# A change to a kernel

A Trainium2 kernel in raw Bass. Each change is traced through the code before it is run; then its result is given, and at the end why.

## The inputs

The reference program's inputs, by name, type and shape:

~~~text
x: float32 [6250, 256]
src: int32 [100000]
dst: int32 [100000]
edge_attr_20: float32 [100000, 20]
L0_gnn_Wf1: float32 [20, 256]
L0_gnn_bf1: float32 [256]
L0_gnn_Wf2: float32 [256, 256]
L0_gnn_bf2: float32 [256]
L0_gnn_Wu1: float32 [256, 256]
L0_gnn_bu1: float32 [256]
L0_gnn_Wu2: float32 [256, 256]
L0_gnn_bu2: float32 [256]
L0_gnn_gamma: float32 [256]
L0_gnn_beta: float32 [256]
L0_mix_Wqkv: float32 [256, 768]
L0_mix_Wproj: float32 [256, 256]
L0_mix_bproj: float32 [256]
L0_mix_ln_g: float32 [256]
L0_mix_ln_b: float32 [256]
L0_mix_Wg1: float32 [256, 64]
L0_mix_bg1: float32 [64]
L0_mix_Wg2: float32 [64, 256]
L0_mix_bg2: float32 [256]
L0_ffn_W_fx: float32 [256, 512]
L0_ffn_b_fx: float32 [512]
L0_ffn_W_x: float32 [256, 512]
L0_ffn_b_x: float32 [512]
L0_ffn_W_slice: float32 [64, 64]
L0_ffn_b_slice: float32 [64]
L0_ffn_W_q: float32 [64, 64]
L0_ffn_W_k: float32 [64, 64]
L0_ffn_W_v: float32 [64, 64]
L0_ffn_W_out: float32 [512, 256]
L0_ffn_b_out: float32 [256]
L0_ffn_temperature: float32 [1, 8, 1, 1]
~~~

## The kernel

This version passes the check below. Parts that the changes do not touch are left out, as marked.

~~~python
from contextlib import ExitStack
import concourse.bass as bass
from concourse import mybir
from concourse.alu_op_type import AluOpType as ALU
F32 = mybir.dt.float32
F32R = mybir.dt.float32r
I32 = mybir.dt.int32
ACT = mybir.ActivationFunctionType
X = mybir.AxisListType.X
ds = bass.ds
P = 128
NODES, C = 6250, 256
CB = C // P
NT = -(-NODES // P)
TAIL = NODES - (NT - 1) * P
NPAD = NT * P
GT = 7
NG = NT // GT
GC = GT * P
HC = GC // 2
# ... lines 21 to 24 left out
EPAD = NCH * EC
TRASH = NODES
PAD_SRC = NODES + P
# ... lines 28 to 30 left out
WINDOWED = 2
# ... lines 32 to 34 left out
FH, FD, FG = 8, 64, 64
HG = FH * FG
HGB = HG // P
EPS = 1e-5
BIAS_ROWS = 33
# ... lines 40 to 54 left out
def combine_moments(nc, dve, m, t0, n, step, base):
# ... lines 56 to 59 left out
    nc.vector.tensor_tensor(d, half(1), half(4), ALU.subtract).then_inc(step, 1)
# ... lines 61 to 69 left out
def clear_table(eng, g, k):
    flat = g.sums_dram[k].rearrange("(p r) c -> p (r c)", p=P)
    width = g.zeros.shape[1]
    for n in range(CLEARS):
        eng.dma_start(flat[:, n * width:(n + 1) * width], g.zeros).then_inc(g.table_clear[k], 16)
def first_layernorm(nc, sem, sb, g):
# ... lines 76 to 91 left out
    weights_in = sem("a_weights_in")
# ... lines 93 to 97 left out
    with nc.Block() as block:
        @block.sync
        def _(sp):
            for k, (t0, n) in enumerate(parts[:-1]):
                sp.dma_start(x[:, t0:t0 + n, :], split_rows(g.x_dram, t0, n)).then_inc(x_in[k], 16)
            sp.wait_ge(tail_clear, 1)
            sp.dma_start(x[0:TAIL, NT - 1, :], g.x_dram[(NT - 1) * P:NODES, :]).then_inc(x_in[last], 16)
            for k, (t0, n) in enumerate(parts):
                sp.wait_ge(xn_ready, t0 + n)
                sp.dma_start(split_rows(g.xn_dram, t0, n), xn[:, t0:t0 + n, :]).then_inc(xn_out, 16)
            sp.wait_ge(xn_out, 16 * len(parts))
        @block.gpsimd
        def _(pool):
            nc.gpsimd.memset(g.zeros, 0.0).then_inc(zero_ready, 1)
            nc.gpsimd.memset(g.ident[:], 0.0).then_inc(filled, 1)
            nc.gpsimd.memset(g.earlier[:], 1.0).then_inc(filled, 1)
            pool.wait_ge(filled, 2)
            nc.gpsimd.affine_select(out=g.ident[:], in_=g.ident[:], compare_op=ALU.not_equal, fill=1.0,
                                    base=0, pattern=[[-1, P]], channel_multiplier=1)
            nc.gpsimd.affine_select(out=g.earlier[:], in_=g.earlier[:], compare_op=ALU.is_gt, fill=0.0,
                                    base=0, pattern=[[-1, P]], channel_multiplier=1)
            nc.gpsimd.iota(g.trash_i[:], pattern=[[0, 1]], base=TRASH, channel_multiplier=1)
        @block.scalar
        def _(act):
            with nc.allow_non_contiguous_dma(reason="bias columns: a few hundred elements"):
                for t, src in g.weights:
                    act.dma_start(t[:], src).then_inc(weights_in, 16)
            act.wait_ge(bias_clear, len(g.biases))
            for whole, _, row in g.biases:
                for k in (0, BIAS_ROWS - 1):
                    act.dma_start(whole[k:k + 1, :], row).then_inc(bias_in, 16)
            act.wait_ge(zero_ready, 1)
            clear_table(act, g, 0)
            for k in range(len(parts)):
                t0, n = parts[k]
                act.wait_ge(var_ready, k + 1)
                nc.scalar.activation(m.rstd[:, t0:t0 + n], m.rstd[:, t0:t0 + n], ACT.Sqrt).then_inc(std_ready, 1)
            act.wait_ge(weights_in, 16 * len(g.weights))
        @block.vector
        def _(dve):
            nc.vector.memset(x[:, NT - 1, :], 0.0).then_inc(tail_clear, 1)
            for whole, _, _ in g.biases:
                nc.vector.memset(whole[:], 0.0).then_inc(bias_clear, 1)
            nc.vector.memset(ones_f[:], 1.0).then_inc(ones_filled, 1)
            dve.wait_ge(ones_filled, 1)
            nc.vector.tensor_copy(g.ones2[:], ones_f[:])
            def gather_stats(k):
                t0, n = parts[k]
                dve.wait_ge(x_in[k], 16)
                for t in range(t0, t0 + n):
                    nc.vector.bn_stats(m.raw[:, t, :], x[:, t, :]).then_inc(stats, 1)
                dve.wait_ge(stats, t0 + n)
                combine_moments(nc, dve, m, t0, n, step, MOMENT_STEPS * k)
                dve.wait_ge(step, MOMENT_STEPS * (k + 1))
                dve.sem_inc(var_ready, 1)
            def normalise(k):
                t0, n = parts[k]
                dve.wait_ge(std_ready, k + 1)
                nc.vector.reciprocal(m.rstd[:, t0:t0 + n], m.rstd[:, t0:t0 + n]).then_inc(rstd_ready, 1)
                dve.wait_ge(rstd_ready, k + 1)
                for t in range(t0, t0 + n):
                    nc.vector.tensor_scalar(xn[:, t, :], x[:, t, :], m.mean[:, t:t + 1],
                                            m.rstd[:, t:t + 1], ALU.subtract, ALU.mult).then_inc(xn_ready, 1)
            for k in range(len(parts)):
                gather_stats(k)
                if k:
                    normalise(k - 1)
            normalise(last)
            dve.wait_ge(bias_in, 32 * len(g.biases))
            for k, (whole, halves, _) in enumerate(g.biases):
                low = slice(BIAS_ROWS - 1, BIAS_ROWS)
                nc.vector.tensor_copy(halves[:], whole[:]).then_inc(halved, 1)
                dve.wait_ge(halved, k + 1)
                nc.vector.tensor_tensor(halves[low, :], whole[low, :], halves[low, :].bitcast(F32), ALU.subtract)
# ... lines 172 to 197 left out
    g.wu1 = sb("wu1", [P, CB, C], F32)
    g.wu2 = sb("wu2", [P, CB, C], F32)
    g.bu1 = sb("bu1", [P, CB], F32)
# ... lines 201 to 229 left out
def messages_and_attention(nc, sem, sb, g):
    HE = EC // 2
# ... lines 232 to 247 left out
    spread = sb("spread", [P, WINDOWED, P], F32)
# ... lines 249 to 252 left out
    hidT = sb("hidT", [P, 2, CB, HE], F32)
# ... lines 254 to 266 left out
    hps = [g.ps[0], g.ps[1]]
# ... lines 268 to 278 left out
    hid_made = sem("e_hid_made")
    hid_ready = sem("e_hid_ready")
# ... lines 281 to 352 left out
    with nc.Block() as block:
        @block.sync
        def _(sp):
# ... lines 356 to 389 left out
            def gram(s, slot):
                if slot == 0:
                    if is_first(s):
                        sp.wait_ge(t_made, T_SCORES + 4 * NG)
# ... lines 394 to 408 left out
            def output(s, slot):
# ... lines 410 to 416 left out
                if slot == 12 and not (isinstance(s, int) and s == NG - 1):
# ... lines 418 to 426 left out
            store_res(NG - 1)
            sp.wait_ge(res_out, 16 * NG)
        @block.gpsimd
        def _(pool):
# ... lines 431 to 492 left out
        @block.tensor
        def _(pe):
            T = nc.tensor
            def hidden(i, p, h):
                c = 2 * i + p
                pe.wait_ge(attr_ready, 2 * c + h + 1)
                for f in range(CB):
                    if not (is_first(c) and h == 0):
                        pe.wait_ge(hid_ready, 2 * (2 * c + h) - 1 + f)
                    mm = T.matmul(hps[f][:], wf1_parts[:, ds(f * P, P)], attr_parts[:, h, :], start=True, stop=True)
                mm.then_inc(hid_made, 1)
            def filt(i, p, j):
                c = 2 * i + p
                h = j // 2
                if j % 2 == 0:
                    pe.wait_ge(hid_ready, 4 * c + 2 * h + 2)
                if not (is_first(c) and j < 2):
                    pe.wait_ge(msg_ready, PAIRS * c + j - 1)
                for t in range(2):
                    out = fps[j % 2][:, ds(t * C, C)]
                    T.matmul(out, g.ones2[:], g.bf2[:], start=True, stop=False)
                    for f in range(CB):
                        mm = T.matmul(out, hidT[:, h, f, ds((2 * (j % 2) + t) * P, P)], g.wf2[:, f, :],
                                      start=False, stop=f == CB - 1)
                mm.then_inc(filt_made, 1)
            def merge(i, p, j):
# ... lines 519 to 528 left out
                for t in range(2):
                    for k, half in enumerate((msg_high, msg_low)):
# ... lines 531 to 533 left out
            def spread_rows(c):
# ... lines 535 to 538 left out
                for k in range(WINDOWED):
                    mm = T.matmul(sps[:, ds(k * C, C)], spread[:, k, :], window[:, k, :], start=True, stop=True)
# ... lines 541 to 566 left out
            def k_product(s, j):
                h, f = j // CB, j % CB
                for b in range(CB):
                    mm = T.matmul(bankK[:, 0:HC], g.wqkv[:, b, ds(C + f * P, P)],
                                  g.xT[:, b, ds(s * GC + h * HC, HC)], start=b == 0, stop=b == CB - 1)
                mm.then_inc(k_made, 1)
            def scores(s, slot):
                if slot < 4:
# ... lines 575 to 577 left out
                    tiles = pair_tiles(slot)
                    turn_rows(bankT, xn[:, tiles[0]:tiles[-1] + 1, :], len(tiles)).then_inc(t_made, 1)
# ... lines 580 to 584 left out
                if isinstance(s, int) and s == NG - 1 and slot == 10:
# ... lines 586 to 590 left out
            def gram(s, slot):
# ... lines 592 to 603 left out
                if GRAM_SLOT < slot <= GRAM_SLOT + GT:
                    t = slot - GRAM_SLOT - 1
                    if t == 0:
                        pe.wait_ge(stage_in, 16 * (NG + s + 1))
                    pe.wait_ge(node_ready, GT * s + t + 1)
                    rows = rows_of(s * GT + t)
                    for b in range(CB):
                        mm = T.matmul(bankG[:, ds(b * C, C)], xn[0:rows, t, ds(b * P, P)], e_node[0:rows, t % 2, :],
                                      start=is_first(s) and t == 0 and b == 0,
                                      stop=isinstance(s, int) and s == NG - 1 and t == GT - 1 and b == CB - 1,
# ... lines 614 to 631 left out
            def output(s, slot):
# ... lines 633 to 642 left out
                if 5 <= slot < 7:
# ... lines 644 to 646 left out
                    for b in range(CB):
                        mm = T.matmul(bankK[0:GH, 0:HC], g.wg1f[:, b, :], turnedT[:, b, ds(h * HC, HC)],
                                      start=b == 0, stop=b == CB - 1)
                    mm.then_inc(k_made, 1)
                if 7 <= slot < 11:
# ... lines 652 to 654 left out
                    T.matmul(bankK[:, 0:HC], g.wg2[:, ds(f * P, P)], hid[:, ds(h * HC, HC)],
                             start=True, stop=True).then_inc(k_made, 1)
                if 8 <= slot < 12:
# ... lines 658 to 660 left out
                    for b in range(CB):
                        mm = T.matmul(bankT[:, 0:HC], g.wqm[:, b, ds(f * P, P)],
                                      g.xT[:, b, ds(s * GC + h * HC, HC)], start=b == 0, stop=b == CB - 1)
                    mm.then_inc(t_made, 1)
                if slot >= 12:
# ... lines 666 to 668 left out
                    for n, t in enumerate(pair_tiles(k)):
# ... lines 670 to 687 left out
        @block.scalar
        def _(act):
            A = nc.scalar
            def silu(i, p, h):
                c = 2 * i + p
                act.wait_ge(hid_made, 2 * c + h + 1)
                if not is_first(c):
                    act.wait_ge(filt_made, PAIRS * (c - 1) + 2 * h + 2)
                for f in range(CB):
                    A.activation(hidT[:, h, f, :], hps[f][:], ACT.Silu, bias=g.bf1[:, f:f + 1]).then_inc(hid_ready, 1)
            def copy_sums(i, p, j):
                c = 2 * i + p
                act.wait_ge(sum_made, PAIRS * c + j + 1)
                if not is_first(i):
                    for k in range(TABLES):
                        act.wait_ge(added[k], 16 * PER * (c - 1))
                A.activation(summed[p][:, ds(2 * j, 2), :], sps[:].rearrange("p (t c) -> p t c", c=C),
                             ACT.Copy).then_inc(sum_ready, 1)
            def high_attr(i, p, h):
                c = 2 * i + p
                act.wait_ge(attr_in[h], 48 * (c + 1))
                if not is_first(c):
                    act.wait_ge(hid_made, 2 * (c - 1) + h + 1)
                A.activation(attr_parts[:, h, :], attr[:, h, :], ACT.Copy).then_inc(attr_rounded, 1)
            def high_half(i, p, j):
                c = 2 * i + p
                act.wait_ge(msg_ready, PAIRS * c + j + 1)
                A.activation(msg_high[:, j % 2, :, :], msg[:, j % 2, :, :], ACT.Copy).then_inc(high_ready, 1)
            def copy_rows(c, p):
# ... lines 717 to 719 left out
                A.activation(gathered[p][:, ds(ET - WINDOWED, WINDOWED), :],
                             sps[:].rearrange("p (t c) -> p t c", c=C), ACT.Copy).then_inc(spread_out, 1)
            def chunk(i, p, last, work):
                if not is_first(2 * i + p):
                    copy_sums(i + p - 1, 1 - p, 3)
# ... lines 725 to 728 left out
                copy_sums(i, p, 0)
# ... lines 730 to 733 left out
                copy_sums(i, p, 1)
# ... lines 735 to 740 left out
                copy_sums(i, p, 2)
# ... lines 742 to 745 left out
            def copy_turned(dst, c0, n):
                A.activation(dst[:, :, ds(c0, n * P)].rearrange("p f (t n) -> p f t n", n=P),
                             bankT[:, 0:n * C].rearrange("p (t f n) -> p f t n", f=CB, n=P),
                             ACT.Copy).then_inc(t_free, 1)
            def scores(s, slot):
                if slot < 4:
                    act.wait_ge(t_made, T_SCORES + 4 * s + slot + 1)
                    copy_turned(g.xT, s * GC + slot * 2 * P, len(pair_tiles(slot)))
                if isinstance(s, int) and s == NG - 1 and slot == 14:
                    act.wait_ge(var_ready, 1)
                    A.activation(m.rstd[:], m.rstd[:], ACT.Sqrt).then_inc(std_ready, 1)
            def gram(s, slot):
                if slot in EXP_SLOTS:
                    j = EXP_SLOTS.index(slot)
                    h, f = j // CB, j % CB
                    n = tail_cols(s, h) if isinstance(s, int) and s == NG - 1 else HC
# ... lines 762 to 765 left out
                    A.activation(turnedT[:, f, ds(h * HC, n)], bankK[:, 0:n], ACT.Exp, bias=g.neg_k_max[:, f:f + 1],
                                 accum_out=g.k_sum[:, f, ds(2 * s + h, 1)]).then_inc(k_free, 1)
            def output(s, slot):
# ... lines 769 to 774 left out
                if 5 <= slot < 7:
                    h = slot - 5
                    act.wait_ge(k_made, k0 + h + 1)
                    A.activation(hid[:, ds(h * HC, HC)], bankK[0:GH, 0:HC], ACT.Gelu,
                                 bias=g.bg1f[:, 0:1]).then_inc(k_free, 1)
                if 7 <= slot < 11:
# ... lines 781 to 783 left out
                    A.activation(gate[:, f, ds(h * HC, HC)], bankK[:, 0:HC], ACT.Sigmoid,
                                 bias=g.bg2[:, f:f + 1]).then_inc(k_free, 1)
# ... lines 786 to 800 left out
            copy_sums(NCH // 2 - 1, 1, 3)
        @block.vector
        def _(dve):
            V = nc.vector
            def low_attr(i, p, h):
                c = 2 * i + p
                dve.wait_ge(attr_rounded, 2 * c + h + 1)
                V.tensor_tensor(attr_parts[64:SPAN, h, :], attr[64:SPAN, h, :],
                                attr_parts[64:SPAN, h, :].bitcast(F32), ALU.subtract).then_inc(attr_ready, 1)
# ... lines 810 to 814 left out
            def indicate(c):
# ... lines 816 to 818 left out
                for k in range(WINDOWED):
                    op = V.tensor_scalar(spread[:, k, :], dst_row[:, ds(k * P, P)],
                                         window_row[:, ds(WINDOWED * c + k, 1)], None, ALU.is_equal)
                op.then_inc(spread_ready, 1)
            def low_half(i, p, j):
                c = 2 * i + p
                dve.wait_ge(high_ready, PAIRS * c + j + 1)
                V.tensor_tensor(msg_low[:, j % 2, :, :], msg[:, j % 2, :, :], msg_high[:, j % 2, :, :].bitcast(F32),
                                ALU.subtract).then_inc(low_ready, 1)
# ... lines 828 to 883 left out
            def scores(s, slot):
# ... lines 885 to 889 left out
                if 5 <= slot < 9:
                    j = slot - 5
                    h, f = j // CB, j % CB
                    n = tail_cols(s, h) if isinstance(s, int) and s == NG - 1 else HC
                    dve.wait_ge(k_made, K_SCORES + 4 * s + j + 1)
                    V.tensor_reduce(g.k_max[:, f, ds(2 * s + h, 1)], bankK[:, 0:n], X, ALU.max).then_inc(k_free, 1)
                if not (isinstance(s, int) and s == NG - 1):
                    return
                if slot == 9:
                    dve.wait_ge(k_free, 1 + 4 * NG)
# ... lines 900 to 951 left out
            def output(s, slot):
# ... lines 953 to 957 left out
                if slot < 4:
                    if slot == 0:
                        dve.wait_ge(stage_in, 16 * (2 * NG + s + 1))
                    before = t0 + slot - 1 if slot >= 2 else t0 - T_OUT_PER + slot + 3
                    dve.wait_ge(t_made, before)
                    for n, t in enumerate(pair_tiles(slot)):
                        op = V.tensor_scalar(xhat[:, slot % 2, n, :], xn[:, t, :], m.mean[:, ds(s * GT + t, 1)],
                                             m.rstd[:, ds(s * GT + t, 1)], ALU.subtract, ALU.mult)
                    op.then_inc(xhat_ready, 1)
                if 4 <= slot < 8:
                    k = slot - 4
                    if k == 0:
                        dve.wait_ge(x_in, 16 * (s + 1) + (16 if isinstance(s, int) and s == NG - 1 else 0))
                    tiles = pair_tiles(k)
                    here = slice(tiles[0], tiles[-1] + 1)
                    V.tensor_tensor(res[:, here, :], res[:, here, :], xn[:, here, :], ALU.add).then_inc(presum_ready, 1)
                if 8 <= slot < 12:
# ... lines 975 to 978 left out
                    cols = gate[:, f, ds(h * HC, HC)]
                    V.tensor_tensor(cols, bankT[:, 0:HC], cols, ALU.mult).then_inc(t_free, 1)
                if slot >= 12:
                    k = slot - 12
                    tiles = pair_tiles(k)
                    here = slice(tiles[0], tiles[-1] + 1)
                    dve.wait_ge(presum_ready, 4 * s + k + 1)
                    dve.wait_ge(k_made, k0 + 6 + k + 1)
                    V.tensor_tensor(res[:, here, :], bankK[:, 0:len(tiles) * C].rearrange("p (t c) -> p t c", c=C),
# ... lines 988 to 1002 left out
            V.tensor_scalar(to_trash[:], src_f[:], trash_f[:, 0:1], -1.0, ALU.subtract, ALU.mult).then_inc(cols_ready, 1)
# ... lines 1004 to 1011 left out
            V.tensor_tensor(extremes[:, 1, :], extremes[:, 1, :], extremes[:, 0, :], ALU.subtract).then_inc(win_step, 1)
# ... lines 1013 to 1015 left out
            V.tensor_tensor(wf1_parts[32:64, :], wf1_raw[32:64, :], wf1_parts[32:64, :].bitcast(F32),
                            ALU.subtract).then_inc(wf1_ready, 1)
# ... lines 1018 to 1021 left out
            V.tensor_reduce(widest[:], ends_all[0:1, 1, :], X, ALU.max).then_inc(win_step, 1)
            V.tensor_scalar(window_row[:], ends_all[:, 0, :], trash_f[:, 0:1], float(-TRASH), ALU.add,
                            ALU.add).then_inc(win_step, 1)
            dve.wait_ge(win_step, 8)
            V.tensor_scalar(wide_i[:], widest[:], float(P), None, ALU.is_ge).then_inc(win_step, 1)
            for t in range(ET):
                equal(0, 0, t)
            indicate(0)
            out_rows(0, 0)
            along(dve, chunk, scores, gram, output)
def update_nodes(nc, sem, sb, g):
    w = g.w
    wx_t = sb("wx_t", [FD, FH, C], F32)
    w_slice = sb("w_slice", [FD, FG], F32)
    b_x = sb("b_x", [FD, FH], F32)
    b_slice = sb("b_slice", [1, FG], F32)
# ... lines 1038 to 1046 stand in the diff
    row_stats = sem("u_row_stats")
    step = sem("u_step")
    root = sem("u_root")
    slice_in = sem("u_slice_in")
    m = g.mom
    parts_in = [sem(f"u_parts_in{p}") for p in range(2)]
    weights = update_weights(sb, g)
    weights_in = sem("u_weights_in")
    res_in = sem("u_res_in")
    agg_ready = sem("u_agg_ready")
    turned = sem("u_turned")
    turn_copied = sem("u_turn_copied")
    hid_made = sem("u_hid_made")
    hid_ready = sem("u_hid_ready")
    h_made = sem("u_h_made")
    h_ready = sem("u_h_ready")
    stats = sem("u_stats")
    chain = sem("u_chain")
    norm_ready = sem("u_norm_ready")
# ... lines 1066 to 1079 stand in the diff
    bps = [g.ps[6], g.ps[7]]
    FOLD_BIAS = 7
    heads = lambda ap: ap.rearrange("p (h n) -> p h n", h=FH)
    wide = lambda ap, n: ap.unsqueeze(2).to_broadcast([n, FH, FG])
    with nc.Block() as block:
        @block.sync
        def _(sp):
# ... lines 1087 to 1092 stand in the diff
        @block.tensor
        def _(pe):
            for s in range(NG):
# ... lines 1096 to 1121 stand in the diff
            pe.wait_ge(hid_ready, 4 * NG)
            for b in range(CB):
                for h in range(FH):
                    nc.tensor.matmul(g.ps[b][:, ds(h * FG, FG)], wx_t[:, h, ds(b * P, P)], w_slice[:],
                                     start=True, stop=True)
            for h in range(FH):
                mm = nc.tensor.matmul(g.ps[2][0:1, ds(h * FG, FG)], b_x[:, h:h + 1], w_slice[:], start=True, stop=True)
            mm.then_inc(folded, 1)
            pe.wait_ge(fold, FOLD_BIAS)
            nc.tensor.matmul(g.ps[3][0:BIAS_ROWS, :], ends[:], bias[:], start=True, stop=True).then_inc(folded, 1)
            for s in range(NG):
                pe.wait_ge(norm_ready, CB * (s + 1))
                for k in range(4):
                    if 4 * s + k >= 2:
                        pe.wait_ge(back_ready, 4 * s + k - 1)
                    for t in range(2 * k, min(2 * k + 2, GT)):
                        for f in range(CB):
                            mm = nc.tensor.transpose(bps[k % 2][:, ds((t % 2 * CB + f) * P, P)],
                                                     hT[:, f, ds(s * GC + t * P, P)], g.ident[:])
                    mm.then_inc(back_made, 1)
        @block.scalar
        def _(act):
            with nc.allow_non_contiguous_dma(reason="bias columns: a few hundred elements"):
                for t, src in weights:
                    act.dma_start(t[:], src).then_inc(weights_in, 16)
                act.dma_start(wx_t[:], w["ffn_W_xT"]).then_inc(slice_in, 16)
                act.dma_start(w_slice[:], w["ffn_W_slice"]).then_inc(slice_in, 16)
                act.dma_start(b_x[:], w["ffn_b_x"].rearrange("(h d) -> d h", h=FH)).then_inc(slice_in, 16)
                act.dma_start(b_slice[:], as_row(w["ffn_b_slice"])).then_inc(slice_in, 16)
                act.dma_start(temp[:], w["ffn_temperature"].rearrange("a h b c -> (a b c) h").to_broadcast([P, FH]))\
                  .then_inc(slice_in, 16)
            for s in range(NG):
                for k in range(4):
                    n = 2 if k < 3 else 1
                    act.wait_ge(turned, 4 * s + k + 1)
# ... lines 1157 to 1172 stand in the diff
            for s in range(NG):
                for f in range(CB):
                    cols = hT[:, f, ds(s * GC, GC)]
                    nc.scalar.activation(cols, cols, ACT.Identity, bias=shift[:, f:f + 1],
# ... lines 1177 to 1184 stand in the diff
                nc.vector.tensor_tensor(heads(bias[:]), heads(g.ps[2][0:1, :]),
                                        b_slice[:].unsqueeze(1).to_broadcast([1, FH, FG]), ALU.add).then_inc(fold, 1)
                dve.wait_ge(fold, 6)
                nc.vector.tensor_tensor(heads(bias[:]), heads(bias[:]), wide(inv_temp[0:1, :], 1),
                                        ALU.mult).then_inc(fold, 1)
                for b in range(CB):
# ... lines 1191 to 1203 stand in the diff
                                        ALU.subtract)
            def gather_sums(s):
                dve.wait_ge(parts_in[s % 2], 32 * (s // 2 + 1))
                a, b = part[s % 2]
# ... lines 1208 to 1213 stand in the diff
                nc.vector.memset(ends[:, k:k + 1], 1.0).then_inc(fold, 1)
            dve.wait_ge(slice_in, 80)
            nc.vector.tensor_scalar(temp[:], temp[:], 0.1, 5.0, ALU.max, ALU.min).then_inc(fold, 1)
            dve.wait_ge(fold, 4)
            nc.vector.reciprocal(inv_temp[:], temp[:]).then_inc(fold, 1)
# ... lines 1219 to 1224 stand in the diff
                    nc.vector.tensor_scalar(hT[:, f, ds(s * GC + h * HC, HC)], hps[f][:, 0:HC],
                                            g.bu2[:, f:f + 1], None, ALU.add).then_inc(h_ready, 1)
                    dve.wait_ge(h_ready, 4 * s + j + 1)
                    n = HC if s < NG - 1 else tail_cols(s, h)
                    nc.vector.bn_stats(raw[:, f, 2 * s + h, :],
                                       hT[:, f, ds(s * GC + h * HC, n)]).then_inc(stats, 1)
            dve.wait_ge(stats, 4 * NG)
            for f in range(CB):
                nc.vector.bn_aggr(mv[:, f, :], raw[:, f, :, :]).then_inc(chain, 1)
            dve.wait_ge(chain, 2)
            nc.vector.tensor_scalar(sd[:], mv[:, :, 1], EPS, None, ALU.add).then_inc(chain, 1)
            fold_slices()
            dve.wait_ge(chain, 4)
            nc.vector.reciprocal(sd[:], sd[:]).then_inc(chain, 1)
            dve.wait_ge(chain, 5)
# ... lines 1240 to 1243 left out
            nc.vector.tensor_tensor(shift[:], g.beta[:], shift[:], ALU.subtract).then_inc(chain, 1)
            dve.wait_ge(res_in, 16)
            for s in range(NG):
# ... lines 1247 to 1259 left out
def slice_tokens(nc, sem, sb, g):
# ... lines 1261 to 1284 left out
    ex = [sb(f"ex_{p}", [P, HG], F32) for p in range(RING)]
    wh = [sb(f"wh_{p}", [P, HG], F32R) for p in range(2)]
    wl = [sb(f"wl_{p}", [P, HG], F32R) for p in range(2)]
# ... lines 1288 to 1310 left out
    with nc.Block() as block:
        @block.tensor
        def _(pe):
# ... lines 1314 to 1320 left out
            def logits(t, r):
                bank = lps[r % 2][:]
# ... lines 1323 to 1325 left out
                nc.tensor.matmul(bank, g.ones2[:], g.logit_bias[:], start=True, stop=False)
                for b in range(CB):
                    for x, y in ((xTh, g.logit_high), (xTh, g.logit_low), (xTl, g.logit_high)):
                        mm = nc.tensor.matmul(bank, x[r % 2][:, b, :], y[:, b, :], start=False,
                                              stop=b == CB - 1 and x is xTl)
# ... lines 1331 to 1338 left out
            def tokens(t, r):
# ... lines 1340 to 1342 left out
                for x, y in ((wh, x2h), (wh, x2l), (wl, x2h)):
                    if x is wl:
                        pe.wait_ge(w_low, 2 * t + 2)
                    for q in range(HGB):
                        mm = nc.tensor.matmul(acc[q][:, 0:XW], x[r % 2][0:rows, ds(q * P, P)], y[r % 2][0:rows, :],
                                              start=is_known(t, 1) and x is wh and y is x2h,
                                              stop=isinstance(t, int) and t == NT - 1 and x is wl)
# ... lines 1350 to 1363 left out
        @block.scalar
        def _(act):
            A = nc.scalar
            def copy_xT(t, r):
                act.wait_ge(turned, t + 1)
                A.activation(xTh[r % 2][:], blocks(tps[:, 0:C]), ACT.Copy).then_inc(xT_high, 1)
            def expo(t, r):
                act.wait_ge(shifted, t + 1)
                A.activation(ex[r][:], ex[r][:], ACT.Exp).then_inc(exp_ready, 1)
            def copy_w(t):
                act.wait_ge(w_turned, t + 1)
                A.activation(g.wT[:, :, ds(t * P, P)], wps[:].rearrange("p (q n) -> p q n", q=HGB),
                             ACT.Copy).then_inc(wT_ready, 1)
            def round_both(t, r):
                act.wait_ge(x2_ready, t + 1)
                if isinstance(t, int) and t == NT - 1:
                    act.wait_ge(tok_made, t - 1)
                A.activation(x2h[r % 2][:], x2[r][:], ACT.Copy).then_inc(x_high, 1)
                act.wait_ge(w_ready, t + 1)
                for k in range(2):
                    cols = ds(k * HG // 2, HG // 2)
                    A.activation(wh[r % 2][:, cols], ex[r][:, cols], ACT.Copy).then_inc(w_high, 1)
            def step(t, r):
                if not is_known(t, LAG):
                    copy_w(t - LAG)
                if exists(t + 1):
                    copy_xT(t + 1, (r + 1) % RING)
                expo(t, r)
                if not is_known(t, 1):
                    round_both(t - 1, (r - 1) % RING)
            copy_xT(0, 0)
            over_tiles(act, step)
            round_both(NT - 1, (NT - 1) % RING)
            for t in range(NT - LAG, NT):
                copy_w(t)
        @block.gpsimd
        def _(pool):
            G = nc.gpsimd
            def low_halves(t, r):
                pool.wait_ge(x_high, t + 1)
                G.tensor_tensor(x2l[r % 2][:], x2[r][:], x2h[r % 2][:].bitcast(F32), ALU.subtract).then_inc(x_low, 1)
                for k in range(2):
                    cols = ds(k * HG // 2, HG // 2)
                    pool.wait_ge(w_high, 2 * t + k + 1)
                    G.tensor_tensor(wl[r % 2][:, cols], ex[r][:, cols], wh[r % 2][:, cols].bitcast(F32),
                                    ALU.subtract).then_inc(w_low, 1)
            def step(t, r):
                if not is_known(t, 1):
                    low_halves(t - 1, (r - 1) % RING)
            over_tiles(pool, step)
            low_halves(NT - 1, (NT - 1) % RING)
        @block.vector
        def _(dve):
            V = nc.vector
            def normalise(t, r):
                if not is_known(t, RING):
                    dve.wait_ge(x_low, t - RING + 1)
                V.tensor_scalar(x2[r][:, 0:C], g.res[:, t, :], m.mean[:, ds(t, 1)], m.rstd[:, ds(t, 1)],
                                ALU.subtract, ALU.mult).then_inc(x2_ready, 1)
            def low_xT(t, r):
                dve.wait_ge(xT_high, t + 1)
                V.tensor_tensor(xTl[r % 2][:], blocks(tps[:, 0:C]), xTh[r % 2][:].bitcast(F32),
                                ALU.subtract).then_inc(xT_low, 1)
# ... lines 1427 to 1456 left out
def slice_attention(nc, sem, sb, g):
# ... lines 1458 to 1466 left out
    tokT = sb("tokT", [P, CB, HG], F32)
    share = sb("share", [1, HG], F32)
    fxT = sb("fxT", [FD, HG], F32)
    qT = sb("qT", [FD, HG], F32)
    kT = sb("kT", [FD, HG], F32)
    v = sb("v", [FG, FH * FD], F32)
    at = sb("at", [FG, HG], F32)
    atT = sb("atT", [FG, HG], F32)
# ... lines 1475 to 1484 left out
    with nc.Block() as block:
        @block.sync
        def _(sp):
            for t, src in ((w_fx, w["ffn_W_fx"].rearrange("(b p) n -> p b n", p=P)),
                           (b_fx, w["ffn_b_fx"].rearrange("(a n) -> a n", a=1)),
                           (w_q, w["ffn_W_q"]), (w_k, w["ffn_W_k"]), (w_v, w["ffn_W_v"]),
                           (w_out, w["ffn_W_out"].rearrange("(h d) n -> d h n", h=FH))):
                sp.dma_start(t[:], src).then_inc(loaded, 16)
        @block.vector
        def _(dve):
# ... lines 1495 to 1529 left out
        @block.scalar
        def _(act):
            act.wait_ge(vec, 18)
            nc.scalar.activation(at[:], at[:], ACT.Exp, scale=float(FD) ** -0.5).then_inc(expo, 1)
        @block.tensor
        def _(pe):
# ... lines 1536 to 1575 left out
def slice_output(nc, sem, sb, g):
    ready = sem("j_ready")
# ... lines 1578 to 1587 left out
    with nc.Block() as block:
        @block.tensor
        def _(pe):
            pe.wait_ge(m_ready, 2)
            for u in range(NT):
                if u % 2 == 0 and u >= 16:
                    pe.wait_ge(ready, u // 2 - 7)
                out = yps[u // 2 % 8][:, ds(u % 2 * C, C)]
                nc.tensor.matmul(out, g.ones2[:], g.b_out[:], start=True, stop=False)
                pe.wait_ge(high_ready, u + 1)
                for x, y in ((w_high, m_high), (w_high, m_low), (w_low, m_high)):
                    if x is w_low:
                        pe.wait_ge(low_ready, u + 1)
                    for q in range(HGB):
                        mm = nc.tensor.matmul(out, x[u % 2][:, q, :], y[:, q, :], start=False,
                                              stop=x is w_low and q == HGB - 1)
                mm.then_inc(multiplied, 1)
        @block.scalar
        def _(act):
            for u in range(NT):
                if u >= 2:
                    act.wait_ge(multiplied, u - 1)
                nc.scalar.activation(w_high[u % 2][:], g.wT[:, :, ds(u * P, P)], ACT.Copy).then_inc(high_ready, 1)
        @block.vector
        def _(dve):
            nc.vector.tensor_copy(m_high[:], g.m_out[:]).then_inc(m_ready, 1)
            dve.wait_ge(m_ready, 1)
            nc.vector.tensor_tensor(m_low[:], g.m_out[:], m_high[:].bitcast(F32), ALU.subtract).then_inc(m_ready, 1)
            def low(u):
                dve.wait_ge(high_ready, u + 1)
                if u >= 2:
                    dve.wait_ge(multiplied, u - 1)
                nc.vector.tensor_tensor(w_low[u % 2][:], g.wT[:, :, ds(u * P, P)], w_high[u % 2][:].bitcast(F32),
                                        ALU.subtract).then_inc(low_ready, 1)
            def add(k):
                n = min(2, NT - 2 * k)
                dve.wait_ge(multiplied, 2 * k + n)
                here = g.res[:, ds(2 * k, n), :]
                nc.vector.tensor_tensor(here, yps[k % 8][:, 0:n * C].rearrange("p (t c) -> p t c", c=C), here,
                                        ALU.add).then_inc(ready, 1)
            for u in range(NT):
                low(u)
                if u % 2 and u >= 3:
                    add(u // 2 - 1)
            add(NT // 2 - 1)
            add(NT // 2)
        @block.sync
        def _(sp):
            done = 0
            whole = NT - 1
            for t0 in range(0, whole, 8):
                sp.wait_ge(ready, t0 // 2 + 4)
                sp.dma_start(split_rows(g.out_dram, t0, 8), g.res[:, t0:t0 + 8, :]).then_inc(stored[0], 16)
                done += 16
            sp.wait_ge(ready, -(-NT // 2))
            sp.dma_start(g.out_dram[whole * P:NODES, :], g.res[0:TAIL, whole, :]).then_inc(stored[1], 16)
            sp.wait_ge(stored[0], done)
            sp.wait_ge(stored[1], 16)
def gps_layer(nc, w, x, attr_T, src_rows, src_cols, dst_cols, dst_late, out):
    with ExitStack() as ctx:
        def sem(name):
            return ctx.enter_context(nc.semaphore(name))
        def sb(name, shape, dt):
            return ctx.enter_context(nc.sbuf_tensor(name, shape, dt))
# ... lines 1652 to 1660 left out
        g.sums_dram = [nc.dram_tensor(f"sums{k}", [ROWS, C], F32).ap() for k in range(TABLES)]
        g.ps = [ctx.enter_context(nc.psum_tensor(f"bank{b}", [P, 512], F32)) for b in range(8)]
# ... lines 1663 to 1666 left out
        g.ones2 = sb("ones2", [BIAS_ROWS, P], F32R)
        g.biases = []
        g.bf2, g.bproj, g.b_out = (bias_row(sb, g, name) for name in ("gnn_bf2", "mix_bproj", "ffn_b_out"))
        with ExitStack() as mixing:
            sb_mix = lambda *a: mixing.enter_context(nc.sbuf_tensor(*a))
            g.weights = mixing_weights(sb_mix, g)
            g.gate = sb_mix("gate", [P, CB, GC], F32)
# ... lines 1674 to 1677 left out
            g.k_max = sb_mix("k_max", [P, CB, 2 * NG], F32)
            g.neg_k_max = sb_mix("neg_k_max", [P, CB], F32)
            g.k_sum = sb_mix("k_sum", [P, CB, 2 * NG], F32)
# ... lines 1681 to 1688 left out
        g.logit_high = sb("logit_high", [P, CB, HG], F32R)
        g.logit_low = sb("logit_low", [P, CB, HG], F32R)
        g.logit_bias = sb("logit_bias", [BIAS_ROWS, HG], F32R)
# ... lines 1692 to 1699 left out
def kernel(**inputs):
# ... lines 1701 to 1706 left out
    src = np.full((EPAD,), PAD_SRC, np.int32)
    src[:EDGES] = a["src"]
    dst = np.zeros((EPAD,), np.int32)
    dst[:EDGES] = a["dst"]
    arrays = {
        "x": a["x"], "attr_T": attr_T, "src_rows": src.reshape(NCH, EC),
        "src_cols": np.ascontiguousarray(src.reshape(-1, P).T),
# ... lines 1714 to 1716 left out
    weights = {k[3:]: v for k, v in a.items() if k.startswith("L0_")}
    weights["mix_WqT"] = np.ascontiguousarray(weights["mix_Wqkv"][:, :C].T)
    weights["ffn_W_xT"] = np.ascontiguousarray(weights.pop("ffn_W_x").reshape(C, FH, FD).transpose(2, 1, 0))
# ... lines 1720 to 1722 left out
    w = {k: declare("w_" + k, v) for k, v in weights.items()}
    arrays.update({"w_" + k: v for k, v in weights.items()})
# ... lines 1725 to 1728 left out
~~~

## The check

Each version is built for the chip and then run in the instruction-level simulator with its race detector on. The run must end, and the outputs must be finite and agree with the reference within bounds. A version can fail by a data race, a semaphore race, a deadlock, NaN or inf, wrong values, a read of memory that it has not written, or a refusal by the build. The simulator fills memory that was never written with NaN and refuses most reads of bytes that still belong to an earlier tile. The race detector takes semaphore waits and drains, with what follows from them, as order. Queue order serves between TensorE's matmuls and transposes, except in the row-tile case below; on another engine it does not order a compute instruction's write after an earlier compute instruction's read, whatever the distance. It also counts as data races, when nothing orders them, two engines on one PSUM bank and 32-partition quadrant, reads included; two matmuls from different row tiles of one tiling mode into one bank and quadrant; and two Pool instructions in which different Q7 cores both read or both write the same 16 partitions, the cores being counted from each operand's start partition. A wait on an engine's compute instruction covers its earlier compute instructions. Most reads of SBUF or PSUM bytes last written under another tensor's name are refused, padding included.

## Change 1, to the kernel above

~~~diff
--- before.py
+++ after.py
@@ -1038,9 +1038,7 @@
     temp = sb("temp", [P, FH], F32)
     inv_temp = sb("inv_temp", [P, FH], F32)
     bias = sb("slice_bias", [1, HG], F32)
-    spread = sb("slice_bias_rows", [BIAS_ROWS, HG], F32)
     ends = sb("slice_bias_ends", [1, BIAS_ROWS], F32)
-    w_logit = sb("w_logit", [P, CB, HG], F32)
     logit_w = sem("u_logit_w")
     fold = sem("u_fold")
     folded = sem("u_folded")
@@ -1066,14 +1064,23 @@
     back_made = sem("u_back_made")
     back_ready = sem("u_back_ready")
     part = [[sb(f"part{p}{k}", [P, GT, C], F32) for k in range(TABLES)] for p in range(2)]
-    aggT = sb("aggT", [P, CB, GC], F32)
-    hidT = sb("u_hidT", [P, CB, GC], F32)
+    agg_high, agg_low = sb("agg_high", [P, CB, GC], F32R), sb("agg_low", [P, CB, GC], F32R)
+    hid_high, hid_low = sb("hid_high", [P, CB, GC], F32R), sb("hid_low", [P, CB, GC], F32R)
+    hidT = [part[p][1][:].rearrange("p t c -> p (t c)").rearrange("p (b n) -> p b n", b=CB) for p in range(2)]
+    wu1h, wu1l = sb("wu1h", [P, CB, C], F32R), sb("wu1l", [P, CB, C], F32R)
+    wu2h, wu2l = sb("wu2h", [P, CB, C], F32R), sb("wu2l", [P, CB, C], F32R)
+    wu_high, wu_low = sem("u_wu_high"), sem("u_wu_low")
+    turn_low = sem("u_turn_low")
+    hid_rounded, hid_lowered = sem("u_hid_rounded"), sem("u_hid_lowered")
     hT = sb("hT", [P, CB, NPAD], F32)
     raw = sb("bn_raw", [P, CB, 2 * NG, 6], F32)
     mv = sb("bn_mv", [P, CB, 2], F32)
     sd = sb("bn_sd", [P, CB], F32)
     scale = sb("bn_scale", [P, CB], F32)
     shift = sb("bn_shift", [P, CB], F32)
+    flat = [part[p][0][:].rearrange("p t c -> p (t c)") for p in range(2)]
+    w_logit = flat[0][:, 0:CB * HG].rearrange("p (b n) -> p b n", b=CB)
+    spread = flat[1][0:BIAS_ROWS, 0:HG]
     turn = [g.ps[0], g.ps[1]]
     ups = [g.ps[2], g.ps[3]]
     hps = [g.ps[4], g.ps[5]]
@@ -1087,6 +1094,7 @@
             for s in range(NG):
                 if s >= 2:
                     sp.wait_ge(turned, 4 * (s - 1))
+                    sp.wait_ge(hid_lowered, 4 * (s - 1))
                 for k in range(TABLES):
                     sp.dma_start(part[s % 2][k][:], split_rows(g.sums_dram[k], s * GT, GT)).then_inc(parts_in[s % 2], 16)
             sp.dma_start(g.res[:], split_rows(g.res_dram, 0, NT)).then_inc(res_in, 16)
@@ -1096,26 +1104,29 @@
                 pe.wait_ge(agg_ready, s + 1)
                 for k in range(4):
                     if 4 * s + k >= 2:
-                        pe.wait_ge(turn_copied, 4 * s + k - 1)
+                        pe.wait_ge(turn_low, 4 * s + k - 1)
                     for t in range(2 * k, min(2 * k + 2, GT)):
                         for b in range(CB):
                             mm = nc.tensor.transpose(turn[k % 2][:, ds((t % 2 * CB + b) * P, P)],
                                                      part[s % 2][0][:, t, ds(b * P, P)], g.ident[:])
                     mm.then_inc(turned, 1)
-                pe.wait_ge(turn_copied, 4 * s + 4)
+                pe.wait_ge(turn_low, 4 * s + 4)
                 if s == 0:
-                    pe.wait_ge(weights_in, 16 * len(weights))
-                for w, src, bank, made, ready in ((g.wu1, aggT, ups, hid_made, hid_ready),
-                                                  (g.wu2, hidT, hps, h_made, h_ready)):
-                    if w is g.wu2:
-                        pe.wait_ge(hid_ready, 4 * s + 4)
+                    pe.wait_ge(wu_low, 2)
+                for wh, wl, high, low, bank, made, ready in (
+                        (wu1h, wu1l, agg_high, agg_low, ups, hid_made, hid_ready),
+                        (wu2h, wu2l, hid_high, hid_low, hps, h_made, h_ready)):
+                    if wh is wu2h:
+                        pe.wait_ge(hid_lowered, 4 * s + 4)
                     for j in range(4):
                         h, f = j // CB, j % CB
                         if 4 * s + j >= 2:
                             pe.wait_ge(ready, 4 * s + j - 1)
                         for b in range(CB):
-                            mm = nc.tensor.matmul(bank[f][:, 0:HC], w[:, b, ds(f * P, P)], src[:, b, ds(h * HC, HC)],
-                                                  start=b == 0, stop=b == CB - 1)
+                            for k, (x, y) in enumerate(((wh, high), (wh, low), (wl, high))):
+                                mm = nc.tensor.matmul(bank[f][:, 0:HC], x[:, b, ds(f * P, P)],
+                                                      y[:, b, ds(h * HC, HC)], start=b == 0 and k == 0,
+                                                      stop=b == CB - 1 and k == 2)
                         mm.then_inc(made, 1)
             pe.wait_ge(slice_in, 80)
             pe.wait_ge(turn_copied, 4 * NG)
@@ -1157,16 +1168,20 @@
                     if s:
                         act.wait_ge(hid_made, 4 * s)
                     nc.scalar.activation(
-                        aggT[:, :, ds(k * 2 * P, n * P)].rearrange("p f (t n) -> p f t n", n=P),
+                        agg_high[:, :, ds(k * 2 * P, n * P)].rearrange("p f (t n) -> p f t n", n=P),
                         turn[k % 2][:, 0:n * C].rearrange("p (t f n) -> p f t n", f=CB, n=P),
                         ACT.Copy).then_inc(turn_copied, 1)
                 for j in range(4):
                     h, f = j // CB, j % CB
                     act.wait_ge(hid_made, 4 * s + j + 1)
+                    cols = ds(h * HC, HC)
+                    nc.scalar.activation(hidT[s % 2][:, f, cols], ups[f][:, 0:HC], ACT.Silu,
+                                         bias=g.bu1[:, f:f + 1]).then_inc(hid_ready, 1)
+                    act.wait_ge(hid_ready, 4 * s + j + 1)
                     if s:
                         act.wait_ge(h_made, 4 * s)
-                    nc.scalar.activation(hidT[:, f, ds(h * HC, HC)], ups[f][:, 0:HC], ACT.Silu,
-                                         bias=g.bu1[:, f:f + 1]).then_inc(hid_ready, 1)
+                    nc.scalar.activation(hid_high[:, f, cols], hidT[s % 2][:, f, cols],
+                                         ACT.Copy).then_inc(hid_rounded, 1)
             act.wait_ge(chain, 3)
             nc.scalar.activation(sd[:], sd[:], ACT.Sqrt).then_inc(chain, 1)
             act.wait_ge(chain, 8)
@@ -1177,8 +1192,27 @@
                                          scale=scale[:, f:f + 1]).then_inc(norm_ready, 1)
             act.wait_ge(step, MOMENT_STEPS)
             nc.scalar.activation(m.rstd[:], m.rstd[:], ACT.Sqrt).then_inc(root, 1)
+        @block.gpsimd
+        def _(pool):
+            for s in range(NG):
+                for j in range(4):
+                    cols = ds(j // CB * HC, HC)
+                    pool.wait_ge(hid_rounded, 4 * s + j + 1)
+                    nc.gpsimd.tensor_tensor(hid_low[:, j % CB, cols], hidT[s % 2][:, j % CB, cols],
+                                            hid_high[:, j % CB, cols].bitcast(F32),
+                                            ALU.subtract).then_inc(hid_lowered, 1)
         @block.vector
         def _(dve):
+            def low_sums(s):
+                for k in range(4):
+                    n = 2 if k < 3 else 1
+                    dve.wait_ge(turn_copied, 4 * s + k + 1)
+                    cols = ds(k * 2 * P, n * P)
+                    tiles = lambda ap: ap.rearrange("p f (t n) -> p f t n", n=P)
+                    nc.vector.tensor_tensor(
+                        tiles(agg_low[:, :, cols]),
+                        turn[k % 2][:, 0:n * C].rearrange("p (t f n) -> p f t n", f=CB, n=P),
+                        tiles(agg_high[:, :, cols].bitcast(F32)), ALU.subtract).then_inc(turn_low, 1)
             def fold_slices():
                 dve.wait_ge(fold, 5)
                 dve.wait_ge(folded, 1)
@@ -1191,13 +1225,13 @@
                     nc.vector.tensor_tensor(heads(w_logit[:, b, :]), heads(g.ps[b][:]), wide(inv_temp[:], P),
                                             ALU.mult).then_inc(logit_w, 1)
                 dve.wait_ge(logit_w, CB)
-                nc.vector.tensor_copy(g.logit_high[:], w_logit[:]).then_inc(logit_w, 1)
+                nc.vector.tensor_copy(g.logit_high[:], w_logit).then_inc(logit_w, 1)
                 dve.wait_ge(logit_w, CB + 1)
-                nc.vector.tensor_tensor(g.logit_low[:], w_logit[:], g.logit_high[:].bitcast(F32), ALU.subtract)
+                nc.vector.tensor_tensor(g.logit_low[:], w_logit, g.logit_high[:].bitcast(F32), ALU.subtract)
                 dve.wait_ge(folded, 2)
-                nc.vector.tensor_copy(spread[:], g.ps[3][0:BIAS_ROWS, :]).then_inc(fold, 1)
+                nc.vector.tensor_copy(spread, g.ps[3][0:BIAS_ROWS, :]).then_inc(fold, 1)
                 dve.wait_ge(fold, 8)
-                nc.vector.tensor_copy(g.logit_bias[:], spread[:]).then_inc(fold, 1)
+                nc.vector.tensor_copy(g.logit_bias[:], spread).then_inc(fold, 1)
                 dve.wait_ge(fold, 9)
                 low = slice(BIAS_ROWS - 1, BIAS_ROWS)
                 nc.vector.tensor_tensor(g.logit_bias[low, :], spread[low, :], g.logit_bias[low, :].bitcast(F32),
@@ -1208,6 +1242,11 @@
                 nc.vector.tensor_tensor(a[:], a[:], b[:], ALU.add).then_inc(agg_ready, 1)
             gather_sums(0)
             dve.wait_ge(weights_in, 16 * len(weights))
+            for k, (w_f, high, low) in enumerate(((g.wu1, wu1h, wu1l), (g.wu2, wu2h, wu2l))):
+                nc.vector.tensor_copy(high[:], w_f[:]).then_inc(wu_high, 1)
+                dve.wait_ge(wu_high, k + 1)
+                nc.vector.tensor_tensor(low[:], w_f[:], high[:].bitcast(F32), ALU.subtract).then_inc(wu_low, 1)
+            low_sums(0)
             nc.vector.memset(ends[:], 0.0).then_inc(fold, 1)
             dve.wait_ge(fold, 1)
             for k in (0, BIAS_ROWS - 1):
@@ -1219,6 +1258,7 @@
             for s in range(NG):
                 if s + 1 < NG:
                     gather_sums(s + 1)
+                    low_sums(s + 1)
                 for j in range(4):
                     h, f = j // CB, j % CB
                     dve.wait_ge(h_made, 4 * s + j + 1)
~~~

### Trace

1. The diff, hunk by hunk.
   - Hunk 1 drops the tensors `spread` and `w_logit`.
   - Hunk 2 drops `aggT` and `hidT`. It adds F32R pairs `agg_high/agg_low`, `hid_high/hid_low`, `wu1h/wu1l` and `wu2h/wu2l`, and semaphores `wu_high`, `wu_low`, `turn_low`, `hid_rounded`, `hid_lowered`. `hidT[p]` becomes a view of `part[p][1]`, `w_logit` a view of `part[0][0]`, and `spread` a view of `part[1][0]`.
   - Hunk 3 adds a `hid_lowered` wait before each reload of `part`.
   - Hunk 4 changes the TensorE waits from `turn_copied` to `turn_low`, and runs three F32R products per block into banks 2 to 5.
   - Hunk 5 makes ScalarE write `agg_high`, `hidT[s % 2]` and `hid_high`.
   - Hunk 6 adds a Pool block writing `hid_low`, and `low_sums` on VectorE.
   - Hunk 7 uses the `w_logit` and `spread` views directly.
   - Hunk 8 splits the weights and calls `low_sums(0)`.
   - Hunk 9 calls `low_sums(s + 1)` inside the main VectorE loop.

2. Shapes. NT = 49, NG = 7, GC = 896 and HC = 448. One `part` tile is 7 * 256 = 1792 floats per partition. `hidT[p]` is 2 x 896 = 1792, an exact fit. `w_logit` takes 2 * 512 = 1024 of 1792, and `spread` takes 512. All stay in bounds and keep the `part` tensor's name.

3. Space. Four F32R tensors of 7168 bytes replace two of that size, 8192 bytes of weight halves are added, and 6144 bytes are dropped: +16384 bytes net. Other allocations are left out, so no total can be formed and no refusal is shown.

4. Are the new operands legal? The Pool subtraction reads `hidT` and `hid_high` and writes `hid_low`, all in SBUF, so the PSUM ban does not apply. `low_sums` has one PSUM input (`turn`) and one SBUF input, inside the one-PSUM-input limit of the Trainium skill's PSUM page. Its PSUM view has three free dims (f, t, n). The matmul moving width is 448, within 512, and the F32R operands are all written as F32R by ScalarE, VectorE or Pool. Nothing refused is visible.

5. Can the reload overwrite `hidT`? For s = 2, the sync queue waits `hid_lowered >= 4`, which means all four Pool reads of group 0. Pool increment j follows `hid_rounded` j+1, hence the ScalarE read too. For s = 6 the wait is 20, which is groups 0 to 4. That closes the reload side. In the other direction, ScalarE's first `hidT[0]` write waits `hid_made >= 1`; TensorE reached it only after `agg_ready >= 1`, the completion of `gather_sums(0)`'s read of `b`. That also closes.

6. Are `hid_high` and `hid_low` overwritten under TensorE? ScalarE waits `h_made >= 4 * s` before writing `hid_high` in group s, and Pool waits `hid_rounded` behind it. At s = 1 that is 4, all of group 0's second products. `agg_high` waits `hid_made >= 4 * s`, and `agg_low` follows through `turn_copied`. These are ordered.

7. Banks 0 and 1: ScalarE reads, then VectorE reads after `turn_copied`, then TensorE rewrites after `turn_low >= 4 * s + k - 1`. For s = 0, k = 2 the value is 1, given by `low_sums(0)` k = 0. No collision.

8. Start-up. VectorE runs `gather_sums(0)` (agg_ready = 1), splits the weights (`wu_low` = 2), then runs `low_sums(0)`. TensorE transposes k = 0, 1; ScalarE copies; VectorE raises `turn_low` to 2; k = 2, 3 follow and `turn_low` reaches 4. TensorE passes `turn_low >= 4` and `wu_low >= 2`. Group 0's first products run: j = 2 waits `hid_ready >= 1` and j = 3 waits 2, both from ScalarE. Pool then brings `hid_lowered` to 4. No stop so far.

9. Group 0's second products: `pe.wait_ge(ready, 4 * s + j - 1)` now has `ready` = `h_ready`. j = 0 and j = 1 go into banks 4 and 5, so `h_made` = 2. At j = 2 TensorE waits `h_ready >= 1`. Who gives that? The only printed increment is VectorE's `tensor_scalar(hT[...], hps[f]...)` with `.then_inc(h_ready, 1)`, in the j loop of VectorE's main loop.

10. Where is VectorE at that moment? After `low_sums(0)` come the small `ends` and `temp` operations, then s = 0 of the main loop: `gather_sums(s + 1)`, `low_sums(s + 1)`, and only then `for j in range(4)`. `gather_sums(1)` needs `parts_in[1] >= 32`; the loads for s = 1 carry no reuse wait, so it completes and `agg_ready` = 2. `low_sums(1)` then starts with `turn_copied >= 4 * 1 + 0 + 1 = 5`.

11. Can `turn_copied` reach 5? ScalarE's fifth copy waits `turned >= 5`. `turned` rises to 5 at TensorE's first transpose group of s = 1. In TensorE's program that stands after all of group 0: both weight passes lie inside the same `for s in range(NG)`. TensorE is held at group 0, second pass, j = 2, with `turned` = 4. Could TensorE reorder past this? The Trainium skill's TensorE page allows only LDWEIGHTS to move ahead; MATMULs stay in program order, and a transpose is a MATMUL. So the fifth `turned` cannot come early.

12. The cycle is therefore closed. VectorE in `low_sums(1)` waits `turn_copied >= 5`; ScalarE waits `turned >= 5`; TensorE waits `h_ready >= 1`; and `h_ready` comes only from VectorE after `low_sums(1)`. Did it exist before the change? Previously `gather_sums(1)` alone preceded the j loop, needing only loads, and `h_ready` 1 followed from `h_made` 1. The new call creates the cycle. No timing avoids it, since each link is program order on one engine.

13. Remaining places. `w_logit` goes into `part[0][0]` after `folded >= 1`, behind group 6's transposes. `spread` goes into `part[1][0]` after `folded >= 2`, behind group 5's transposes. Pool's column slices all start at partition 0, so each core keeps its own 16 partitions. These would be sound, but the `w_logit` and `spread` writes are not reached.

14. Weighing: no race, NaN or uninitialised read is met before the stop, and an unseen space total is only a remote possibility. The wait in step 12 fails on every schedule, in group 0, with `h_made` = 2, `turned` = 4 and `turn_copied` = 4. The forecast is a deadlock between VectorE, ScalarE and TensorE.

Verdict before the run: it deadlocks (chance of passing: 2 in 100).

### Result

The version deadlocked.

~~~text
DeadlockException: Deadlock detected!
simulate(): machine quiescent with 53 timeline(s) still parked — deadlock:
  core 0 I-21649: parked on SemWait { wait: SyncWait { sync_type: semaphore, id: 195, ant_name: Some("u_turned"), wait_mode: sem_ge_imm, wait_value: Some(8), wait_reg: None }, receive_overhead_ns: 0 }
  core 0 I-21726: parked on SemWait { wait: SyncWait { sync_type: semaphore, id: 200, ant_name: Some("u_h_ready"), wait_mode: sem_ge_imm, wait_value: Some(1), wait_reg: None }, receive_overhead_ns: 29 }
  core 0 I-22399: parked on SemWait { wait: SyncWait { sync_type: semaphore, id: 195, ant_name: Some("u_turned"), wait_mode: sem_ge_imm, wait_value: Some(5), wait_reg: None }, receive_overhead_ns: 4 }
  core 0 I-22620: parked on SemWait { wait: SyncWait { sync_type: semaphore, id: 209, ant_name: Some("u_hid_rounded"), wait_mode: sem_ge_imm, wait_value: Some(5), wait_reg: None }, receive_overhead_ns: 35 }
  core 0 I-22622: parked on Device
~~~

## Trying a fix

Step 12 found it. `u_h_ready` at 1 is TensorE and `u_turned` at 5 is ScalarE; `u_turned` at 8 is the sync queue's load for s = 3, `u_hid_rounded` at 5 is Pool in group 1. `low_sums(s + 1)` belongs after group s's j loop.

~~~diff
--- before.py
+++ after.py
@@ -1259,5 +1259,4 @@
                 if s + 1 < NG:
                     gather_sums(s + 1)
-                    low_sums(s + 1)
                 for j in range(4):
                     h, f = j // CB, j % CB
@@ -1269,4 +1268,6 @@
                     nc.vector.bn_stats(raw[:, f, 2 * s + h, :],
                                        hT[:, f, ds(s * GC + h * HC, n)]).then_inc(stats, 1)
+                if s + 1 < NG:
+                    low_sums(s + 1)
             dve.wait_ge(stats, 4 * NG)
             for f in range(CB):
~~~

VectorE now gives all four `h_ready` increments of group s before it waits for group s + 1's `turn_copied`. `gather_sums(s + 1)` stays ahead, so `agg_ready` lets TensorE start the next transposes. Counts, banks and SBUF space do not change, and the old run got past allocation. The remaining risk is a second fault in later groups or the reused `part` views, which the deadlock hid; the traced waits cover those reuses. Chance of passing: 88 in 100.

The patched version passed the check.

The run confirms that the deadlock is gone and that the later groups and the reused `part` views pass the check; the patched version was not run on a chip. The patch cures the fault. It keeps the three-product scheme and the early `gather_sums(s + 1)`, and moves only `low_sums(s + 1)`; in TensorE's program group s + 1's transposes already follow both products of group s. Calling `low_sums(s)` at the head of iteration s, in place of both calls, would likely serve as well.

## Why change 1 failed

The deciding rule comes from the code: an engine passes its waits in program order, so an increment behind a wait cannot help to satisfy that wait. Before the change only `gather_sums(s + 1)` stood ahead of the j loop, and for s = 0 it needed only loads. On a chip. The version should hang too (not run), since the Trainium skill's page on hangs lists unsatisfiable semaphore waits.

The trace in hindsight. The forecast was right, and by the true cause. Steps 9 to 12 decided it, and their counts hold: `h_made` = 2, `h_ready` = 0, `turned` = 4 and `turn_copied` = 4. The printed messages show the waits of TensorE and ScalarE; none names VectorE's wait for `turn_copied` at 5, which follows from the code and is borne out by the patch, which moves only that call. Step 8's "Pool then brings `hid_lowered` to 4" agrees with where Pool and the sync queue stopped. Step 3's +16384 bytes recounts, and its doubt about space is settled, since the simulator ran. The claims of step 13 on `w_logit` and `spread` lie beyond the stop; the patched version leaves those lines alone and passed, so they hold under the check. No second fault showed.

To carry over. When a change adds a look-ahead step for the next group on one engine, check that the engines feeding that step issue their next-group work before waiting for anything the first engine gives only after it.
